# A change to a kernel

A Trainium2 kernel in Tile. Each change is traced through the code before it is run; then its result is given, and at the end why.

## The inputs

From the reference program:

~~~python
kernel_name = 'mk_cond_seq_d2_seqx_r2_c47fb6'
~~~

The reference program's inputs, by name, type and shape:

~~~text
x: float32 [32, 128, 512]
cond_1024: float32 [32, 512]
mask_BxS_bk0: bool [32, 128]
L0_cond_ada_w: float32 [512, 1536]
L0_cond_ada_b: float32 [1536]
L0_cond_ssm_w1: float32 [512, 512]
L0_cond_ssm_b1: float32 [512]
L0_cond_ssm_w2: float32 [512, 512]
L0_cond_ssm_b2: float32 [512]
L0_cond_bwd_w1: float32 [512, 512]
L0_cond_bwd_b1: float32 [512]
L0_cond_bwd_w2: float32 [512, 512]
L0_cond_bwd_b2: float32 [512]
L0_cond_ffada_w: float32 [512, 1536]
L0_cond_ffada_b: float32 [1536]
L0_cond_ff_w1: float32 [512, 1024]
L0_cond_ff_b1: float32 [1024]
L0_cond_ff_w2: float32 [1024, 512]
L0_cond_ff_b2: float32 [512]
L1_cond_ln1_w: float32 [512]
L1_cond_ln1_b: float32 [512]
L1_cond_ln2_w: float32 [512]
L1_cond_ln2_b: float32 [512]
L1_cond_wq: float32 [512, 512]
L1_cond_bq: float32 [512]
L1_cond_wk: float32 [512, 512]
L1_cond_bk: float32 [512]
L1_cond_wv: float32 [512, 512]
L1_cond_bv: float32 [512]
L1_cond_wo: float32 [512, 512]
L1_cond_bo: float32 [512]
L1_cond_wt_attn: float32 [512, 1024]
L1_cond_bt_attn: float32 [1024]
L1_cond_wt_ffn: float32 [512, 1024]
L1_cond_bt_ffn: float32 [1024]
L1_cond_w1: float32 [512, 2048]
L1_cond_b1: float32 [2048]
L1_cond_w2: float32 [2048, 512]
L1_cond_b2: float32 [512]
~~~

## The kernel

This version passes the check below.

~~~python
import math
from contextlib import ExitStack
import concourse.bass as bass
import concourse.tile as tile
from concourse import mybir
from concourse.masks import make_identity
from concourse._compat import with_exitstack
F32 = mybir.dt.float32
FPR = mybir.dt.float32r
I32 = mybir.dt.int32
BF16 = mybir.dt.bfloat16
U8 = mybir.dt.uint8
U32 = mybir.dt.uint32
AF = mybir.ActivationFunctionType
ALU = mybir.AluOpType
AX = mybir.AxisListType
PSUM = bass.MemoryType.PSUM
DRAM = bass.MemoryType.DRAM
B, S, D = 32, 128, 512
NH, HD = 16, 32
LAG = 2
NOSLOT = 8192.0
@with_exitstack
def tile_kernel(ctx: ExitStack, tc: tile.TileContext, a: dict, out: bass.AP):
    nc = tc.nc
    P = 128
    cp = ctx.enter_context(tc.tile_pool(name="const", bufs=1))
    wp = ctx.enter_context(tc.tile_pool(name="w", bufs=40))
    rawp = ctx.enter_context(tc.tile_pool(name="raw", bufs=4))
    xp = ctx.enter_context(tc.tile_pool(name="x", bufs=8))
    sp = ctx.enter_context(tc.tile_pool(name="tmp", bufs=2))
    sm = ctx.enter_context(tc.tile_pool(name="small", bufs=3))
    dp = ctx.enter_context(tc.tile_pool(name="dram", bufs=1, space=DRAM))
    psy = ctx.enter_context(tc.tile_pool(name="psy", bufs=4, space=PSUM))
    psh = ctx.enter_context(tc.tile_pool(name="psh", bufs=2, space=PSUM))
    pst = ctx.enter_context(tc.tile_pool(name="pst", bufs=2, space=PSUM))
    uid = [0]
    def nm(s):
        uid[0] += 1
        return f"{s}_{uid[0]}"
    x_src = [a["x"][b] for b in range(B)]
    def load_x(src, b):
        t = xp.tile([P, D], F32, tag="x", name=nm("x"))
        nc.sync.dma_start(t, src[b])
        return t
    ident = cp.tile([P, P], F32, name="ident")
    make_identity(nc, ident)
    cond = sp.tile([P, D], F32, tag="xh", name="cond")
    nc.sync.dma_start(cond[:B, :], a["cond_1024"])
    abc = tc.alloc_tile_pool(name="abc", bufs=1, reuse_waits="tile")
    mrow = abc.tile([B, P // 4], I32, name="mrow")
    nc.scalar.dma_start(mrow, a["mask_BxS_bk0"])
    mrowf = sm.tile([B, P], F32, tag="mrowf", name="mrowf", bufs=1)
    nc.vector.tensor_copy(mrowf, mrow.bitcast(U8))
    ones = abc.tile([P, P], F32, name="ones")
    nc.vector.memset(ones, 1.0)
    upper = abc.tile([P, P], F32, name="upper")
    nc.gpsimd.affine_select(upper, ones, pattern=[[1, P]], compare_op=ALU.is_ge, fill=0.0, base=0,
                            channel_multiplier=-1)
    upper_s = abc.tile([B, B], F32, name="upper_s")
    nc.gpsimd.affine_select(upper_s, ones[:B, :B], pattern=[[1, B]], compare_op=ALU.is_ge, fill=0.0, base=-1,
                            channel_multiplier=-1)
    iota_i = sp.tile([P, 4, P], I32, tag="nf", name="iota_i", bufs=3)[:, 0, :]
    nc.gpsimd.iota(iota_i, pattern=[[1, P]], base=0, channel_multiplier=0)
    iota128 = abc.tile([P, P], F32, name="iota128")
    nc.vector.tensor_copy(iota128, iota_i)
    seg4 = abc.tile([P, 4], F32, name="seg4")
    nc.vector.tensor_copy(seg4, iota_i[:, :4])
    tok_i = abc.tile([P, 2, B], I32, name="tok_i")
    nc.gpsimd.iota(tok_i[:, 0, :], pattern=[[0, B]], base=0, channel_multiplier=1)
    nc.gpsimd.iota(tok_i[:, 1, :], pattern=[[1, B]], base=0, channel_multiplier=0)
    tok_sb = abc.tile([P, 2, B], BF16, name="tok_sb")
    nc.vector.tensor_copy(tok_sb, tok_i)
    vec_rows = [
        ("L0_cond_ssm_b1", 4), ("L0_cond_bwd_b1", 4), ("L0_cond_ff_b1", 8),
        ("L1_cond_bq", 4), ("L1_cond_bk", 4), ("L1_cond_b1", 16),
        ("L1_cond_ln1_w", 4), ("L1_cond_ln1_b", 4), ("L1_cond_ln2_w", 4), ("L1_cond_ln2_b", 4),
    ]
    COL = {}
    nvec = 0
    for name, n in vec_rows:
        COL[name] = nvec
        nvec += n
    cols = cp.tile([P, nvec], F32, name="cols")
    def load_vecs():
        vrow = sp.tile([P, D], F32, tag="xh", name="vrow")[:, :P]
        for name, n in vec_rows:
            nc.sync.dma_start(vrow[COL[name] : COL[name] + n, :], a[name].rearrange("(n p) -> n p", p=P))
        pt = pst.tile([P, 4, P], F32, tag="t", name=nm("pt"))
        nc.tensor.transpose(pt[:, 0, :nvec], vrow[:nvec, :], ident[:nvec, :nvec])
        nc.vector.tensor_copy(cols, pt[:, 0, :nvec])
    def row_bcast(pool, name, tag):
        t = pool.tile([P, D], F32, tag=tag, name=nm("row"), bufs=1)
        nc.sync.dma_start(t, a[name].unsqueeze(0).to_broadcast([P, D]))
        return t
    sil = sp.tile([P, D], F32, tag="xh", name="sil")
    nc.scalar.activation(sil[:B, :], cond[:B, :], AF.Silu)
    sT = cp.tile([P, 4, B], F32, name="sT")
    tT = cp.tile([P, 4, B], F32, name="tT")
    for src, dst in ((sil, sT), (cond, tT)):
        pt = pst.tile([P, 4, P], F32, tag="t", name=nm("pt"))
        for c in range(4):
            nc.tensor.transpose(pt[:, c, :B], src[:B, c * P : (c + 1) * P], ident[:B, :B])
        nc.vector.tensor_copy(dst, pt[:, :, :B])
    last_load = [None]
    def load_raw(src, kc, pool=None, tag="raw"):
        t = (pool or rawp).tile([P, D], F32, tag=tag, name=nm("raw"))
        last_load[0] = nc.sync.dma_start(t, src[kc * P : (kc + 1) * P, :])
        return t
    def ada(parts, pool=None, tag="raw", cols=True):
        n = len(parts)
        brow = sp.tile([P, D], F32, tag="xh", name=nm("brow"))
        for j, (wn, bn, lt, cb) in enumerate(parts):
            nc.sync.dma_start(
                brow[32 * j : 32 * j + 32, :],
                a[bn][cb * D : (cb + 1) * D].unsqueeze(0).to_broadcast([32, D]),
            )
        ps = psh.tile([P, D], F32, tag="h", name=nm("ada"))
        for j, (wn, bn, lt, cb) in enumerate(parts):
            for kc in range(4):
                raw = load_raw(a[wn][:, cb * D : (cb + 1) * D], kc, pool, tag)
                nc.tensor.matmul(
                    ps[32 * j : 32 * j + 32, :], lt[:, kc, :], raw,
                    start=(kc == 0), stop=(kc == 3), tile_position=(0, 32 * j),
                )
        emb = sp.tile([P, D], F32, tag="o", name=nm("emb"), bufs=3)
        nc.vector.tensor_tensor(emb[: 32 * n, :], ps[: 32 * n, :], brow[: 32 * n, :], ALU.add)
        if not cols:
            return emb
        pt = pst.tile([P, 4, P], F32, tag="t", name=nm("pt"))
        for c in range(4):
            nc.tensor.transpose(
                pt[:, c, : 32 * n], emb[: 32 * n, c * P : (c + 1) * P], ident[: 32 * n, : 32 * n]
            )
        return emb, pt
    def l0_ada(wn, bn, key):
        emb, pt = ada([(wn, bn, sT, 1), (wn, bn, sT, 0), (wn, bn, sT, 2)])
        sc = cp.tile([P, 4, B], F32, name="sc" + key)
        sh = cp.tile([P, 4, B], F32, name="sh" + key)
        nc.vector.tensor_scalar_add(sc, pt[:, :, 0:32], 1.0)
        nc.vector.tensor_copy(sh, pt[:, :, 32:64])
        g = dp.tile([B, D], F32, name="gate" + key)
        nc.sync.dma_start(g, emb[64:96, :])
        return sc, sh, g
    def l1_ada():
        emb, pt = ada([
            ("L1_cond_wt_attn", "L1_cond_bt_attn", tT, 0), ("L1_cond_wt_attn", "L1_cond_bt_attn", tT, 1),
            ("L1_cond_wt_ffn", "L1_cond_bt_ffn", tT, 0), ("L1_cond_wt_ffn", "L1_cond_bt_ffn", tT, 1),
        ])
        res = []
        for i, (wn, bn) in enumerate((("L1_cond_ln1_w", "L1_cond_ln1_b"), ("L1_cond_ln2_w", "L1_cond_ln2_b"))):
            sc1 = sm.tile([P, 4, B], F32, tag="sc1", name=nm("sc1"), bufs=2)
            nc.vector.tensor_scalar_add(sc1, pt[:, :, 64 * i + 32 : 64 * i + 64], 1.0)
            sc = cp.tile([P, 4, B], F32, name=f"scL{i}")
            sh = cp.tile([P, 4, B], F32, name=f"shL{i}")
            wcol = cols[:, COL[wn] : COL[wn] + 4].unsqueeze(2).to_broadcast([P, 4, B])
            bcol = cols[:, COL[bn] : COL[bn] + 4].unsqueeze(2).to_broadcast([P, 4, B])
            nc.vector.tensor_tensor(sc, sc1, wcol, ALU.mult)
            nc.vector.tensor_tensor(sc1, sc1, bcol, ALU.mult)
            nc.vector.tensor_tensor(sh, sc1, pt[:, :, 64 * i : 64 * i + 32], ALU.add)
            res.append((sc, sh))
        return res
    def prep(src, pool=None, tag="w", eng=None):
        pool = pool or wp
        res = []
        def gen():
            for kc in range(4):
                raw = load_raw(src, kc)
                hi = pool.tile([P, D], FPR, tag=tag, name=nm("whi"))
                lo = pool.tile([P, D], FPR, tag=tag, name=nm("wlo"))
                nc.scalar.copy(hi, raw)
                (eng or nc.vector).tensor_tensor(lo, raw, hi.bitcast(F32), ALU.subtract)
                res.append((hi, lo))
                yield
        return res, gen()
    def run(g):
        for _ in g:
            pass
    def ln_stats(xs, eps):
        n = len(xs)
        st = sm.tile([P, n, 6], F32, tag=f"st{n}", name=nm("st"))
        mv = sm.tile([P, n, 2], F32, tag=f"mv{n}", name=nm("mv"))
        for i in range(n):
            nc.vector.bn_stats(st[:, i, :], xs[i])
            nc.vector.bn_aggr(mv[:, i, :], st[:, i, :])
        v = sm.tile([P, n], F32, tag=f"v{n}", name=nm("v"))
        nc.vector.tensor_scalar_add(v, mv[:, :, 1], eps)
        nmean = sm.tile([P, n], F32, tag=f"nm{n}", name=nm("nmean"))
        nc.vector.tensor_scalar_mul(nmean, mv[:, :, 0], -1.0)
        yi = sm.tile([P, n], I32, tag=f"yi{n}", name=nm("yi"))
        y = yi.bitcast(F32)
        w = sm.tile([P, n], F32, tag=f"nw{n}", name=nm("nw"))
        nc.vector.tensor_scalar(yi, v.bitcast(I32), 1, None, ALU.logical_shift_right)
        nc.vector.tensor_scalar(yi, yi, -1, 0x5F3759DF, ALU.mult, ALU.add)
        for _ in range(3):
            nc.vector.tensor_tensor(w, y, y, ALU.mult)
            nc.vector.scalar_tensor_tensor(w, w, -0.5, v, ALU.mult, ALU.mult)
            nc.vector.scalar_tensor_tensor(y, w, 1.5, y, ALU.add, ALU.mult)
        return nmean, y
    def ln(xs, b0, sc, sh, eps, nh, nl):
        n = len(xs)
        nmean, y = ln_stats(xs, eps)
        yield
        for i in range(n):
            b = b0 + i
            xh = sp.tile([P, D], F32, tag="xh", name=nm("xh"))
            nc.gpsimd.tensor_scalar(xh, xs[i], nmean[:, i : i + 1], y[:, i : i + 1], ALU.add, ALU.mult)
            pt = pst.tile([P, 4, P], F32, tag="t", name=nm("pt"))
            for c in range(4):
                nc.tensor.transpose(pt[:, c, :], xh[:, c * P : (c + 1) * P], ident)
            nf = sp.tile([P, 4, P], F32, tag="nf", name=nm("nf"), bufs=3)
            for c in range(4):
                nc.scalar.activation(
                    nf[:, c, :], pt[:, c, :], AF.Identity, scale=sc[:, c, b : b + 1], bias=sh[:, c, b : b + 1]
                )
            tok = slice(i * P, (i + 1) * P)
            nc.vector.tensor_copy(nh[:, :, tok], nf)
            nc.vector.tensor_tensor(nl[:, :, tok], nf, nh[:, :, tok].bitcast(F32), ALU.subtract)
            yield
    def mlp(hp, TB, nh, nl, w1, w2, nmc, gelu, bcol, hooks):
        nb = TB // P
        ys = [psy.tile([P, D], F32, tag="y", name=nm("y")) for _ in range(nb)]
        hs = {}
        for m in range(nmc + LAG):
            if m < nmc:
                ph = psh.tile([P, TB], F32, tag="h", name=nm("ph"))
                u, ms = w1[m // 4], slice((m % 4) * P, (m % 4) * P + P)
                n = 0
                for kc in range(4):
                    whi, wlo = u[kc]
                    for l, rr in ((whi, nh), (whi, nl), (wlo, nh)):
                        nc.tensor.matmul(ph, l[:, ms], rr[:, kc, :], start=(n == 0), stop=(n == 11))
                        n += 1
                g = hp.tile([P, TB], F32, tag="g", name=nm("g"), bufs=2)
                nc.scalar.activation(g, ph, gelu, bias=cols[:, bcol[m] : bcol[m] + 1])
                gh = hp.tile([P, TB], FPR, tag="gh", name=nm("gh"), bufs=4)
                gl = hp.tile([P, TB], FPR, tag="gl", name=nm("gl"), bufs=4)
                nc.vector.tensor_copy(gh, g)
                nc.vector.tensor_tensor(gl, g, gh.bitcast(F32), ALU.subtract)
                hs[m] = (gh, gl)
            done = [m - LAG] if LAG <= m < nmc else list(range(nmc - LAG, nmc)) if m == nmc else []
            for bi in range(nb):
                tok = slice(bi * P, bi * P + P)
                for mm in done:
                    gh, gl = hs[mm]
                    whi, wlo = w2[mm // 4][mm % 4]
                    nc.tensor.matmul(ys[bi], gh[:, tok], whi, start=(mm == 0), stop=False)
                    nc.tensor.matmul(ys[bi], gh[:, tok], wlo, start=False, stop=False)
                    nc.tensor.matmul(ys[bi], gl[:, tok], whi, start=False, stop=(mm == nmc - 1))
            for h in hooks.get(m, ()):
                h()
        return ys
    def store(dst, t):
        nc.sync.dma_start(dst, t)
    def colrange(name, n):
        return list(range(COL[name], COL[name] + n))
    abn = tc.alloc_tile_pool(name="abn", bufs=2, reuse_waits="tile")
    abh = tc.alloc_tile_pool(name="abh", bufs=2, reuse_waits="tile")
    def new_n(pool, TB):
        return (
            pool.tile([P, 4, TB], FPR, tag="nh", name=nm("nh")),
            pool.tile([P, 4, TB], FPR, tag="nl", name=nm("nl")),
        )
    emb = ada([("L0_cond_ada_w", "L0_cond_ada_b", sT, j) for j in (1, 0, 2)], wp, "w", cols=False)
    nc.vector.tensor_scalar_add(emb[0:32, :], emb[0:32, :], 1.0)
    scale_A = dp.tile([B, D], F32, name="scale_A")
    shift_A = dp.tile([B, D], F32, name="shift_A")
    gate_A = dp.tile([B, D], F32, name="gate_A")
    nc.sync.dma_start(scale_A, emb[0:32, :])
    nc.sync.dma_start(shift_A, emb[32:64, :])
    nc.sync.dma_start(gate_A, emb[64:96, :])
    pt = pst.tile([P, 4, P], F32, tag="t", name=nm("pt"))
    nc.tensor.transpose(pt[:, 1, :B], mrowf, ident[:B, :B])
    mcol = abc.tile([P, B], F32, name="mcol")
    nc.vector.tensor_copy(mcol, pt[:, 1, :B])
    rtot = sm.tile([B, 1], F32, tag="rtot", name="rtot", bufs=1)
    nc.vector.tensor_reduce(rtot, mrowf, AX.X, ALU.add)
    rtb = sp.tile([P, D], F32, tag="xh", name="rtb")[:B, :P]
    nc.vector.tensor_copy(rtb, rtot.to_broadcast([B, P]))
    pp = psh.tile([P, D], F32, tag="h", name=nm("pos"))
    nc.tensor.matmul(pp[:, :B], upper, mcol, start=True, stop=False)
    nc.tensor.matmul(pp[:, :B], rtb, upper_s, start=False, stop=True)
    pn = psh.tile([P, D], F32, tag="h", name=nm("cnt"))
    nc.tensor.matmul(pn[:, :1], rtb, ones[:B, :1], start=True, stop=True)
    cnt = abc.tile([P, 1], I32, name="cnt")
    nc.vector.tensor_copy(cnt, pn[:, :1])
    slot = abc.tile([P, B], F32, name="slot")
    nc.vector.tensor_scalar_add(slot, pp[:, :B], -1.0 - NOSLOT)
    nc.vector.tensor_tensor(slot, slot, mcol, ALU.mult)
    nc.vector.tensor_scalar_add(slot, slot, NOSLOT)
    slot_i = abc.tile([P, B], I32, name="slot_i")
    nc.vector.tensor_copy(slot_i, slot)
    part_i = sm.tile([P, 2, B], I32, tag="part_i", name="part_i", bufs=1)
    nc.vector.tensor_scalar(part_i[:, 0, :], slot_i, 127, None, ALU.bitwise_and)
    nc.vector.tensor_scalar(part_i[:, 1, :], slot_i, 7, None, ALU.logical_shift_right)
    part = abc.tile([P, 2, B], F32, name="part")
    nc.vector.tensor_copy(part, part_i)
    def token_list():
        rh = sm.tile([P, B, 3, 4], BF16, tag="rh", name=nm("rh"), bufs=1)
        nc.vector.tensor_tensor(
            rh[:, :, 2, :], part[:, 1, :].unsqueeze(2).to_broadcast([P, B, 4]),
            seg4.unsqueeze(1).to_broadcast([P, B, 4]), ALU.is_equal)
        for k in range(2):
            nc.vector.tensor_tensor(
                rh[:, :, k, :], rh[:, :, 2, :], tok_sb[:, k, :].unsqueeze(2).to_broadcast([P, B, 4]), ALU.mult)
        pl = psh.tile([P, D], F32, tag="h", name=nm("pl"))
        for q in range(4):
            oh = sp.tile([P, 8, P], BF16, tag="nf", name=nm("onehot"), bufs=3)
            nc.vector.tensor_tensor(
                oh, iota128.unsqueeze(1).to_broadcast([P, 8, P]),
                part[:, 0, 8 * q : 8 * q + 8].unsqueeze(2).to_broadcast([P, 8, P]), ALU.is_equal)
            for k in range(8):
                b = 8 * q + k
                nc.tensor.matmul(pl[:, :12], oh[:, k, :], rh[:, b, :, :], start=(b == 0), stop=(b == B - 1))
        idf = sm.tile([P, 4], F32, tag="idf", name=nm("idf"), bufs=2)
        nc.vector.tensor_scalar_mul(idf, pl[:, 4:8], float(P))
        nc.vector.tensor_tensor(idf, pl[:, 0:4], idf, ALU.add)
        ids = sm.tile([P, 4], I32, tag="ids", name=nm("ids"), bufs=2)
        nc.vector.tensor_copy(ids, idf)
        bids = sm.tile([P, 4], I32, tag="bids", name=nm("bids"), bufs=2)
        nc.vector.tensor_copy(bids, pl[:, 4:8])
        sf = sm.tile([P, 4], F32, tag="sf", name=nm("sf"), bufs=2)
        nc.vector.tensor_scalar(sf, pl[:, 8:12], -NOSLOT, NOSLOT, ALU.mult, ALU.add)
        nc.vector.tensor_tensor(sf, sf, idf, ALU.add)
        sids = sm.tile([P, 4], I32, tag="sids", name=nm("sids"), bufs=2)
        nc.vector.tensor_copy(sids, sf)
        return ids.bitcast(U32), bids.bitcast(U32), sids.bitcast(U32)
    def gather(dst, src, idx, n):
        return nc.gpsimd.indirect_dma_start(
            out=dst, out_offset=None, in_=src, in_offset=bass.IndirectOffsetOnAxis(ap=idx, axis=0),
            bounds_check=n - 1, oob_is_err=False)
    x_flat = a["x"].rearrange("b s d -> (b s) d")
    x1 = dp.tile([B * S, D], F32, name="x1")
    def gather_x(ids):
        xs = []
        for i in range(4):
            t = xp.tile([P, D], F32, tag="x", name=nm("xg"))
            w = gather(t, x_flat, ids[:, i : i + 1], B * S)
            xs.append(t)
        return xs, w
    def sel_norm(xs, xg, bids, nh, nl):
        n = 4
        nmean, rstd = ln_stats(xs, 1e-6)
        for i in range(n):
            E = []
            for src, tag in ((scale_A, "gh"), (shift_A, "gl")):
                t = abh.tile([P, D], F32, tag=tag, name=nm("E"), bufs=4)
                with tc.issue_after(xg.ins):
                    last = gather(t, src, bids[:, i : i + 1], B)
                E.append(t)
            xh = sp.tile([P, D], F32, tag="xh", name=nm("xh"))
            nc.vector.tensor_scalar(xh, xs[i], nmean[:, i : i + 1], rstd[:, i : i + 1], ALU.add, ALU.mult)
            nc.vector.tensor_tensor(xh, xh, E[0], ALU.mult)
            nc.vector.tensor_tensor(xh, xh, E[1], ALU.add)
            pt = pst.tile([P, 4, P], F32, tag="t", name=nm("pt"))
            for c in range(4):
                nc.tensor.transpose(pt[:, c, :], xh[:, c * P : (c + 1) * P], ident)
            tok = slice(i * P, (i + 1) * P)
            nc.scalar.copy(nh[:, :, tok], pt)
            nc.vector.tensor_tensor(nl[:, :, tok], pt, nh[:, :, tok].bitcast(F32), ALU.subtract)
        return last
    def sel_mlp(nh, nl, xs, bids, sids, hooks):
        Gs = []
        for i in range(4):
            G = abh.tile([P, D], F32, tag="G", name=nm("G"), bufs=4)
            gather(G, gate_A, bids[:, i : i + 1], B)
            Gs.append(G)
        for i in range(4):
            gr = sp.tile([P, D], F32, tag="o", name=nm("gr"), bufs=3)
            nc.gpsimd.tensor_tensor(gr, Gs[i], rowA, ALU.mult)
            nc.gpsimd.tensor_tensor(xs[i], xs[i], gr, ALU.add)
        ys = mlp(abh, 512, nh, nl, [wA["ssm_w1"], wA["bwd_w1"]], [wA["ssm_w2"], wA["bwd_w2"]], 8, AF.Gelu,
                 colrange("L0_cond_ssm_b1", 4) + colrange("L0_cond_bwd_b1", 4), hooks)
        ws = []
        for i in range(4):
            nc.vector.tensor_tensor(ys[i], ys[i], Gs[i], ALU.mult)
            t = sp.tile([P, D], F32, tag="o", name=nm("o"), bufs=3)
            nc.vector.tensor_tensor(t, ys[i], xs[i], ALU.add)
            w = nc.gpsimd.indirect_dma_start(
                out=x1[:, :], out_offset=bass.IndirectOffsetOnAxis(ap=sids[:, i : i + 1], axis=0), in_=t,
                in_offset=None, bounds_check=B * S - 1, oob_is_err=False)
            for w0 in ws:
                tc.declare_no_dep(w.ins, w0.ins, reason="the rows of different slots are different")
            ws.append(w)
        return ws
    ids0, bids0, sids0 = token_list()
    xs0, xg0 = gather_x(ids0)
    wA = {}
    for k in ("ssm_w1", "ssm_w2", "bwd_w1", "bwd_w2"):
        wA[k], g = prep(a["L0_cond_" + k], eng=nc.gpsimd if k.endswith("w2") else None)
        run(g)
        if k == "ssm_w1":
            load_vecs()
    rowA = row_bcast(abh, "L0_cond_ssm_b2", "rowA")
    rowA2 = row_bcast(abh, "L0_cond_bwd_b2", "rowB")
    nc.vector.tensor_tensor(rowA, rowA, rowA2, ALU.add)
    rowB = row_bcast(abh, "L0_cond_ff_b2", "rowB")
    nA = new_n(abn, 512)
    eg = sel_norm(xs0, xg0, bids0, *nA)
    SYNC = mybir.DependencyInfo(mybir.DependencyClass.Sync, mybir.DependencyReason.DATA)
    with tc.issue_after(last_load[0].ins):
        for k in range(8):
            w = nc.sync.dma_start(x1[k * 512 : (k + 1) * 512, :], x_flat[k * 512 : (k + 1) * 512, :])
            tc.add_manual_dep(w.ins, eg.ins.name, SYNC, reason="after the loads that the first layer waits for")
    x2 = [dp.tile([P, D], F32, name=f"x2_{b}") for b in range(B)]
    x3 = [dp.tile([P, D], F32, name=f"x3_{b}") for b in range(B)]
    adas = {}
    def unitsB():
        return [a["L0_cond_ff_w1"][:, 0:512], a["L0_cond_ff_w2"][0:512, :],
                a["L0_cond_ff_w1"][:, 512:1024], a["L0_cond_ff_w2"][512:1024, :]]
    def unitsC():
        return [a["L1_cond_" + k] for k in ("wq", "wk", "wv", "wo")]
    def unitsD():
        r = []
        for u in range(4):
            r.append(a["L1_cond_w1"][:, u * 512 : (u + 1) * 512])
            r.append(a["L1_cond_w2"][u * 512 : (u + 1) * 512, :])
        return r
    wB, wC, wD = [], [], []
    uB, uC, uD = unitsB(), unitsC(), unitsD()
    def prep_into(lst, src, pool=None, tag="w"):
        def f():
            res, g = prep(src, pool, tag)
            lst.append(res)
            run(g)
        return f
    hooks = {
        0: [lambda: adas.__setitem__("B", l0_ada("L0_cond_ffada_w", "L0_cond_ffada_b", "B"))],
        1: [prep_into(wB, uB[0])],
        4: [prep_into(wB, uB[1])],
        4 + LAG: [prep_into(wB, uB[2])],
        8: [prep_into(wB, uB[3])],
    }
    scat = sel_mlp(*nA, xs0, bids0, sids0, hooks)
    n_sel = nc.values_load(cnt[0:1, 0:1], min_val=0, max_val=B * S,
                           skip_runtime_bounds_check_because="a count of 4096 mask entries")
    with tc.For_i(512, n_sel, 512) :
        nc.vector.tensor_scalar_add(seg4, seg4, 4.0)
        idsL, bidsL, sidsL = token_list()
        xsL, xgL = gather_x(idsL)
        nL = new_n(abn, 512)
        sel_norm(xsL, xgL, bidsL, *nL)
        for w in sel_mlp(*nL, xsL, bidsL, sidsL, {}):
            for w0 in scat:
                tc.declare_no_dep(w.ins, w0.ins, reason="the rows of different slots are different")
    def load_x1(b):
        t = xp.tile([P, D], F32, tag="x", name=nm("x"))
        ld = nc.sync.dma_start(t, x1[b * P : (b + 1) * P, :])
        for w in scat:
            tc.add_manual_dep(ld.ins, w.ins.name, SYNC, reason="the rows of the selected tokens")
        return t
    x_cur = [load_x1(i) for i in range(4)]
    n_cur = new_n(abn, 512)
    for k in range(4):
        tok = slice(k * P, k * P + P)
        run(ln(x_cur[k : k + 1], k, adas["B"][0], adas["B"][1], 1e-6, n_cur[0][:, :, tok], n_cur[1][:, :, tok]))
    x_next = [load_x1(4 + i) for i in range(4)]
    for i in range(8):
        hooks = {}
        def add(m, f):
            hooks.setdefault(m, []).append(f)
        if i == 1:
            add(1, lambda: adas.__setitem__("L1", l1_ada()))
        if i == 3:
            add(2, prep_into(wC, uC[0]))
        if i == 7:
            add(4, prep_into(wC, uC[1]))
            add(4 + LAG, prep_into(wC, uC[2]))
            add(8, prep_into(wC, uC[3]))
        if i < 7:
            nn, xs = new_n(abn, 512), x_next
            g = ln(xs, (i + 1) * 4, adas["B"][0], adas["B"][1], 1e-6, *nn)
            for m in (1, 4, 5, 6, 7):
                add(m, lambda g=g: next(g, None))
        Gs = []
        for bi in range(4):
            G = abh.tile([P, D], F32, tag="G", name=nm("G"), bufs=4)
            nc.sync.dma_start(G, adas["B"][2][i * 4 + bi : i * 4 + bi + 1, :].to_broadcast([P, D]))
            Gs.append(G)
        ys = mlp(abh, 512, *n_cur, [wB[0], wB[2]], [wB[1], wB[3]], 8, AF.Gelu_apprx_tanh,
                 colrange("L0_cond_ff_b1", 8), hooks)
        for bi in range(4):
            t = sp.tile([P, D], F32, tag="o", name=nm("o"), bufs=3)
            nc.vector.tensor_tensor(t, ys[bi], rowB, ALU.add)
            nc.vector.tensor_tensor(t, t, Gs[bi], ALU.mult)
            nc.gpsimd.tensor_tensor(t, t, x_cur[bi], ALU.add)
            store(x2[i * 4 + bi], t)
        if i < 7:
            n_cur, x_cur = nn, xs
            if i < 6:
                x_next = [load_x1((i + 2) * 4 + k) for k in range(4)]
    abh.release()
    abn.release()
    abc.release()
    cpool = tc.alloc_tile_pool(name="cpool", bufs=2, reuse_waits="tile")
    scC, shC = adas["L1"][0]
    scD, shD = adas["L1"][1]
    bvr = row_bcast(cpool, "L1_cond_bv", "bvr")
    bor = row_bcast(cpool, "L1_cond_bo", "bor")
    SCALE = 1.0 / math.sqrt(HD)
    NB2 = B // 2
    xc, nC, q_, k_, v_, o_ = {}, {}, {}, {}, {}, {}
    def ln2(src, i, cp_, pool, sc, sh, store_n, store_x):
        if cp_ == 0:
            store_n[i] = new_n(pool, 256)
            store_x[i] = []
        b = 2 * i + cp_
        x_t = load_x(src, b)
        store_x[i].append(x_t)
        nh, nl = store_n[i]
        tok = slice(cp_ * P, cp_ * P + P)
        run(ln([x_t], b, sc, sh, 1e-5, nh[:, :, tok], nl[:, :, tok]))
    def qkv_half(i, h):
        if h == 0:
            q_[i] = cpool.tile([P, 4, 256], F32, tag="q", name=nm("q"))
            k_[i] = cpool.tile([P, 4, 256], F32, tag="k", name=nm("k"))
            v_[i] = []
        nh, nl = nC[i]
        for wu, bn, dst in ((wC[0], "L1_cond_bq", q_[i]), (wC[1], "L1_cond_bk", k_[i])):
            ph = psh.tile([P, 2, 256], F32, tag="h", name=nm("ph"))
            for cc in range(2):
                c = 2 * h + cc
                n = 0
                for kc in range(4):
                    whi, wlo = wu[kc]
                    for l, rr in ((whi, nh), (whi, nl), (wlo, nh)):
                        nc.tensor.matmul(ph[:, cc, :], l[:, c * P : (c + 1) * P], rr[:, kc, :],
                                         start=(n == 0), stop=(n == 11))
                        n += 1
                nc.vector.tensor_scalar(dst[:, c, :], ph[:, cc, :], cols[:, COL[bn] + c : COL[bn] + c + 1], None,
                                        ALU.add)
        ph = psh.tile([P, D], F32, tag="h", name=nm("ph"))
        tok = slice(h * P, h * P + P)
        n = 0
        for kc in range(4):
            whi, wlo = wC[2][kc]
            for l, rr in ((nh, whi), (nh, wlo), (nl, whi)):
                nc.tensor.matmul(ph, l[:, kc, tok], rr, start=(n == 0), stop=(n == 11))
                n += 1
        v = cpool.tile([P, D], F32, tag="v", name=nm("v"), bufs=5)
        nc.vector.tensor_tensor(v, ph, bvr, ALU.add)
        v_[i].append(v)
    def scores(i, h):
        Ss = [psy.tile([P, 4, P], F32, tag="y", name=nm("S")) for _ in range(4)]
        for cc in range(2):
            c = 2 * h + cc
            for b in range(2):
                tok = slice(b * P, b * P + P)
                for j in range(4):
                    js = slice(32 * j, 32 * j + 32)
                    nc.tensor.matmul(Ss[j][:, cc * 2 + b, :], q_[i][js, c, tok], k_[i][js, c, tok],
                                     start=True, stop=True, tile_position=(32 * j, 0))
        p = cpool.tile([P, 4, 4, P], F32, tag="p", name=nm("p"), bufs=2)
        mx = sm.tile([P, 4, 4], F32, tag="mx", name=nm("mx"))
        ss = sm.tile([P, 4, 4], F32, tag="ss", name=nm("ss"))
        for j in range(4):
            nc.vector.tensor_reduce(mx[:, j, :], Ss[j], AX.X, ALU.max)
            nc.vector.tensor_scalar_mul(mx[:, j, :], mx[:, j, :], -SCALE)
            for cb in range(4):
                nc.scalar.activation(p[:, j, cb, :], Ss[j][:, cb, :], AF.Exp, bias=mx[:, j, cb : cb + 1],
                                     scale=SCALE, accum_out=ss[:, j, cb : cb + 1])
            nc.vector.reciprocal(ss[:, j, :], ss[:, j, :])
            nc.gpsimd.tensor_tensor(p[:, j, :, :], p[:, j, :, :],
                                    ss[:, j, :].unsqueeze(2).to_broadcast([P, 4, P]), ALU.mult)
        return p
    def av(i, h, p):
        if h == 0:
            o_[i] = (cpool.tile([P, 4, 256], FPR, tag="oh", name=nm("oh"), bufs=1),
                     cpool.tile([P, 4, 256], FPR, tag="ol", name=nm("ol"), bufs=1))
        oh, ol = o_[i]
        pa = psh.tile([P, 4, P], F32, tag="h", name=nm("pa"))
        for cc in range(2):
            for b in range(2):
                cb = cc * 2 + b
                pt = pst.tile([P, 4, P], F32, tag="t", name=nm("pt"))
                for j in range(4):
                    nc.tensor.transpose(pt[:, j, :], p[:, j, cb, :], ident)
                pT = sp.tile([P, 4, P], F32, tag="nf", name=nm("pT"), bufs=3)
                if b == 0:
                    nc.scalar.copy(pT, pt)
                else:
                    nc.vector.tensor_copy(pT, pt)
                for j in range(4):
                    hd = 4 * (2 * h + cc) + j
                    nc.tensor.matmul(pa[32 * j : 32 * j + 32, cb, :], v_[i][b][:, hd * HD : hd * HD + HD],
                                     pT[:, j, :], start=True, stop=True, tile_position=(0, 32 * j))
        ohs = oh[:, 2 * h : 2 * h + 2, :].rearrange("p c t -> p (c t)")
        ols = ol[:, 2 * h : 2 * h + 2, :].rearrange("p c t -> p (c t)")
        paf = pa.rearrange("p c t -> p (c t)")
        nc.scalar.copy(ohs, paf)
        nc.vector.tensor_tensor(ols, paf, ohs.bitcast(F32), ALU.subtract)
    def oproj(i):
        oh, ol = o_.pop(i)
        for b in range(2):
            tok = slice(b * P, b * P + P)
            ph = psh.tile([P, D], F32, tag="h", name=nm("ph"))
            n = 0
            for kc in range(4):
                whi, wlo = wC[3][kc]
                for l, rr in ((oh, whi), (oh, wlo), (ol, whi)):
                    nc.tensor.matmul(ph, l[:, kc, tok], rr, start=(n == 0), stop=(n == 11))
                    n += 1
            t = sp.tile([P, D], F32, tag="o", name=nm("o"), bufs=3)
            nc.vector.tensor_tensor(t, ph, bor, ALU.add)
            nc.gpsimd.tensor_tensor(t, t, xc[i][b], ALU.add)
            store(x3[2 * i + b], t)
    for cp_ in range(2):
        ln2(x2, 0, cp_, cpool, scC, shC, nC, xc)
    for h in range(2):
        qkv_half(0, h)
    for cp_ in range(2):
        ln2(x2, 1, cp_, cpool, scC, shC, nC, xc)
    pend = None
    for i in range(NB2):
        for h in range(2):
            p = scores(i, h)
            if i + 1 < NB2:
                qkv_half(i + 1, h)
            if i + 2 < NB2:
                ln2(x2, i + 2, h, cpool, scC, shC, nC, xc)
            if pend is not None:
                av(*pend)
                if pend[1] == 1:
                    oproj(pend[0])
            pend = (i, h, p)
            if (i, h) == (8, 0):
                prep_into(wD, uD[0])()
            if (i, h) == (NB2 - 1, 0):
                prep_into(wD, uD[1])()
                prep_into(wD, uD[2])()
            if (i, h) == (NB2 - 1, 1):
                prep_into(wD, uD[3])()
    av(*pend)
    oproj(pend[0])
    prep_into(wD, uD[4])()
    cpool.release()
    dn = tc.alloc_tile_pool(name="dpool", bufs=2, reuse_waits="tile")
    nD, xd = {}, {}
    b2r = row_bcast(dn, "L1_cond_b2", "b2r")
    for cp_ in range(2):
        ln2(x3, 0, cp_, dn, scD, shD, nD, xd)
    wx = []
    for u in range(5, 8):
        pool = tc.alloc_tile_pool(name=f"wx{u}", bufs=8, reuse_waits="tile")
        wx.append(pool)
        prep_into(wD, uD[u], pool, "w")()
    for i in range(NB2):
        hooks = {}
        if i + 1 < NB2:
            hooks[2] = [lambda: ln2(x3, i + 1, 0, dn, scD, shD, nD, xd)]
            hooks[6] = [lambda: ln2(x3, i + 1, 1, dn, scD, shD, nD, xd)]
        ys = mlp(dn, 256, *nD[i], [wD[0], wD[2], wD[4], wD[6]], [wD[1], wD[3], wD[5], wD[7]], 16, AF.Gelu,
                 colrange("L1_cond_b1", 16), hooks)
        for bi in range(2):
            t = sp.tile([P, D], F32, tag="o", name=nm("o"), bufs=3)
            nc.vector.tensor_tensor(t, ys[bi], b2r, ALU.add)
            nc.gpsimd.tensor_tensor(t, t, xd[i][bi], ALU.add)
            store(out[2 * i + bi], t)
    for pool in reversed(wx):
        pool.release()
    dn.release()
_INS = [
    "x", "cond_1024", "mask_BxS_bk0",
    "L0_cond_ada_w", "L0_cond_ada_b", "L0_cond_ssm_w1", "L0_cond_ssm_b1", "L0_cond_ssm_w2", "L0_cond_ssm_b2",
    "L0_cond_bwd_w1", "L0_cond_bwd_b1", "L0_cond_bwd_w2", "L0_cond_bwd_b2", "L0_cond_ffada_w", "L0_cond_ffada_b",
    "L0_cond_ff_w1", "L0_cond_ff_b1", "L0_cond_ff_w2", "L0_cond_ff_b2",
    "L1_cond_ln1_w", "L1_cond_ln1_b", "L1_cond_ln2_w", "L1_cond_ln2_b", "L1_cond_wq", "L1_cond_bq",
    "L1_cond_wk", "L1_cond_bk", "L1_cond_wv", "L1_cond_bv", "L1_cond_wo", "L1_cond_bo",
    "L1_cond_wt_attn", "L1_cond_bt_attn", "L1_cond_wt_ffn", "L1_cond_bt_ffn",
    "L1_cond_w1", "L1_cond_b1", "L1_cond_w2", "L1_cond_b2",
]
def kernel(**inputs):
    import numpy as _np
    import concourse.bacc as _bacc
    from concourse.bass_utils import run_bass_kernel_spmd as _run
    nc = _bacc.Bacc("TRN2", target_bir_lowering=False, num_devices=1)
    arrays, args = {}, {}
    for name in _INS:
        v = _np.ascontiguousarray(inputs[name])
        if v.dtype == _np.bool_:
            v = v.view(_np.int32)
        arrays[f"in_{name}_dram"] = v
        args[name] = nc.dram_tensor(
            f"in_{name}_dram", v.shape, mybir.dt.from_np(v.dtype), kind="ExternalInput"
        ).ap()
    out = nc.dram_tensor("out_0_dram", (B, S, D), F32, kind="ExternalOutput").ap()
    with tile.TileContext(nc, schedule_with_timeline_sim=True) as tc:
        tile_kernel(tc, args, out)
    r = _run(nc, [arrays], core_ids=[0])
    return r.results[0]["out_0_dram"]
~~~

## The check

Each version is built for the chip and then run in the instruction-level simulator with its race detector on. The run must end, and the outputs must be finite and agree with the reference within bounds. A version can fail by a data race, a semaphore race, a deadlock, NaN or inf, wrong values, a read of memory that it has not written, or a refusal by the build. The simulator fills memory that was never written with NaN and refuses most reads of bytes that still belong to an earlier tile. Tile gives a tile its slot at its first write; tiles of one tag take their slots in the order in which the code first writes them, while other ready work may be reordered; a deadlock over slots is found when the kernel is built.

## Change 1, to the kernel above

~~~diff
--- before.py
+++ after.py
@@ -346,7 +346,7 @@
             for src, tag in ((scale_A, "gh"), (shift_A, "gl")):
                 t = abh.tile([P, D], F32, tag=tag, name=nm("E"), bufs=4)
                 with tc.issue_after(xg.ins):
-                    last = gather(t, src, bids[:, i : i + 1], B)
+                    gather(t, src, bids[:, i : i + 1], B)
                 E.append(t)
             xh = sp.tile([P, D], F32, tag="xh", name=nm("xh"))
             nc.vector.tensor_scalar(xh, xs[i], nmean[:, i : i + 1], rstd[:, i : i + 1], ALU.add, ALU.mult)
@@ -358,7 +358,6 @@
             tok = slice(i * P, (i + 1) * P)
             nc.scalar.copy(nh[:, :, tok], pt)
             nc.vector.tensor_tensor(nl[:, :, tok], pt, nh[:, :, tok].bitcast(F32), ALU.subtract)
-        return last
     def sel_mlp(nh, nl, xs, bids, sids, hooks):
         Gs = []
         for i in range(4):
@@ -396,12 +395,12 @@
     nc.vector.tensor_tensor(rowA, rowA, rowA2, ALU.add)
     rowB = row_bcast(abh, "L0_cond_ff_b2", "rowB")
     nA = new_n(abn, 512)
-    eg = sel_norm(xs0, xg0, bids0, *nA)
+    sel_norm(xs0, xg0, bids0, *nA)
     SYNC = mybir.DependencyInfo(mybir.DependencyClass.Sync, mybir.DependencyReason.DATA)
-    with tc.issue_after(last_load[0].ins):
-        for k in range(8):
-            w = nc.sync.dma_start(x1[k * 512 : (k + 1) * 512, :], x_flat[k * 512 : (k + 1) * 512, :])
-            tc.add_manual_dep(w.ins, eg.ins.name, SYNC, reason="after the loads that the first layer waits for")
+    def copy_x(m):
+        with tc.issue_after(last_load[0].ins):
+            for k in (2 * m - 2, 2 * m - 1):
+                nc.sync.dma_start(x1[k * 256 : (k + 1) * 256, :], x_flat[k * 256 : (k + 1) * 256, :])
     x2 = [dp.tile([P, D], F32, name=f"x2_{b}") for b in range(B)]
     x3 = [dp.tile([P, D], F32, name=f"x3_{b}") for b in range(B)]
     adas = {}
@@ -424,13 +423,11 @@
             lst.append(res)
             run(g)
         return f
-    hooks = {
-        0: [lambda: adas.__setitem__("B", l0_ada("L0_cond_ffada_w", "L0_cond_ffada_b", "B"))],
-        1: [prep_into(wB, uB[0])],
-        4: [prep_into(wB, uB[1])],
-        4 + LAG: [prep_into(wB, uB[2])],
-        8: [prep_into(wB, uB[3])],
-    }
+    hooks = {m: [lambda m=m: copy_x(m)] for m in range(1, 9)}
+    hooks[0] = [lambda: adas.__setitem__("B", l0_ada("L0_cond_ffada_w", "L0_cond_ffada_b", "B"))]
+    hooks[1].append(prep_into(wB, uB[0]))
+    hooks[4].append(prep_into(wB, uB[1]))
+    hooks[4 + LAG].append(prep_into(wB, uB[2]))
     scat = sel_mlp(*nA, xs0, bids0, sids0, hooks)
     n_sel = nc.values_load(cnt[0:1, 0:1], min_val=0, max_val=B * S,
                            skip_runtime_bounds_check_because="a count of 4096 mask entries")
@@ -454,6 +451,7 @@
     for k in range(4):
         tok = slice(k * P, k * P + P)
         run(ln(x_cur[k : k + 1], k, adas["B"][0], adas["B"][1], 1e-6, n_cur[0][:, :, tok], n_cur[1][:, :, tok]))
+    prep_into(wB, uB[3])()
     x_next = [load_x1(4 + i) for i in range(4)]
     for i in range(8):
         hooks = {}
~~~

### Trace

1. The diff, hunk by hunk.
- `sel_norm`: the name `last` and `return last` go. The gathers into tags "gh"/"gl" stay.
- Top level: `eg = sel_norm(...)` becomes a bare call. The eight 512-row copies x to x1, with a Sync edge on `eg`, become `copy_x(m)`: two 256-row copies under `issue_after(last_load[0].ins)`.
- `hooks`: `copy_x(m)` at m = 1..8. The preps of uB[0], uB[1], uB[2] are appended at 1, 4, 6, and the prep of uB[3] leaves m = 8.
- After the four `ln` runs of `x_cur`: `prep_into(wB, uB[3])()`. Tags "raw" and "w".

2. Coverage of x1. For m = 1, k is 0 and 1, rows 0..511. For m = 4, k is 6 and 7, rows 1536..2047. For m = 8, k is 14 and 15, rows 3584..4095. `mlp` runs `range(nmc + LAG)` = 0..9, so every hook from 0 to 8 is called. `m=m` binds the loop value. All 4096 rows are written once, in disjoint pieces.

3. The removed wait. The edge on `eg` only delayed the copies after a gather from scale_A/shift_A into "gh"/"gl" tiles, so no bytes of x1 hung on it. `last` had no other reader: the call in the loop ignores the result. The order between copy and scatter comes from Tile's tracking. The scatter names `out=x1[:, :]`, traced after `mlp` returns and thus after every hook, so each scatter depends on all sixteen copies as a write after a write. `declare_no_dep` lifts only scatter against scatter.

4. The order of wB. uB[0], uB[1], uB[2] are appended in the first `mlp`, and uB[3] before the i loop. So `[wB[0], wB[2]]` and `[wB[1], wB[3]]` hold the right weights when `mlp` first indexes them.

5. What does `last_load[0]` name at each call? The call reads it when the hook runs, not when the dict is made.
- m = 1: `copy_x` stands first in the list, so it is the last load of `l0_ada` at hook 0.
- m = 2, 3, 4: the kc = 3 load of uB[0] (at 4 the copy again precedes the prep).
- m = 5, 6: the kc = 3 load of uB[1].
- m = 7, 8: the kc = 3 load of uB[2].
Both that load and the copies are on `nc.sync`, so the block gives each copy an edge that places it behind that load in the sync queue.

6. Can those loads be issued before the scatters? Count tag "w", `bufs=40`. The first `ada` puts 12 raw tiles there, which are released after its matmuls. Each `prep` takes 4 × 2 = 8 tiles. wA holds 4 × 8 = 32. All of wA is read again by `sel_mlp` inside `tc.For_i(512, n_sel, 512)`, so none of these 32 slots is released until the loop is done. uB[0] takes 8 more: 32 + 8 = 40, which is full. The first `whi` of uB[1] is the 41st live tile and has to wait for a wA release, hence for the loop.

7. In the passing version this is harmless. Nothing the loop needs depends on uB[1] or later, so their preps can be placed behind the loop. The copies there hung on the last load of wA (`bwd_w2`), whose w slots were available.

8. Tag "raw", `rawp` with `bufs=4`. The 4 raws of uB[0] are freed by its `nc.scalar.copy(hi, raw)` and the subtraction, which have slots. Then the 4 raws of uB[1] can be loaded, so the copies at m = 5, 6 can go. These 4 raws are released only after their `hi` and `lo` have been written, and those wait for w slots. So all four raw slots remain held by uB[1].

9. The loads of uB[2] therefore cannot get a raw slot: even its kc = 0 load waits for `hi` of uB[1] kc = 0, and its kc = 3 load for kc = 3. The copies of m = 7 and 8 (rows 3072..4095) stand behind that kc = 3 load.

10. Does something allow these copies to come after the loop? The scatters of the first `sel_mlp` write x1 and depend on all copies. The scatters in the loop body also write `x1[:, :]` after the copies in trace order; their `declare_no_dep` names only `scat`. So the loop needs the copies too. The chain closes: loop scatter → copies m = 7, 8 → uB[2] kc = 3 load → raw slot of uB[1] → `whi`/`wlo` of uB[1] → w slot of wA → last read of wA in the loop → loop. The runtime trip count does not matter, since the loop is traced whatever n_sel is.

11. Is there another store of slots? `prep_into(wB, uB[1])` passes `pool=None`, so `wp`; `load_raw(src, kc)` in `prep` takes no pool, so `rawp`. The 12 early `ada` tiles are already counted as released. Nothing relieves the count.

12. Remaining place: the moved uB[3] prep comes after the loop in trace order, with wA free by then. Its raws follow uB[2]'s in tag order. It adds nothing to the cycle. Operands are plain DRAM-to-DRAM copies with 256 × 512 fp32 on both sides, as legal in form as the earlier 512-row ones.

13. Weighing. Coverage, order with the scatters and weight order hold. The edge from the late copies to uB[2]'s last load makes a cycle over the "w" and "raw" slots that no schedule avoids, and it is met when the kernel is built, before any value is computed. The forecast is a deadlock.

Verdict before the run: it deadlocks (chance of passing: 6 in 100).

### Result

The version deadlocked.

~~~text
DeadlockException: Deadlock detected!
Tile raw_192_913 (needed by I-914, InstDMACopy from kernel.py::108) is waiting for a slot of tag 'raw' of pool 'raw' (bufs=4); all of that tag's slots are held by raw_172_823, raw_175_829, raw_178_835, raw_181_841.
Tile whi_173_825 (needed by I-827, InstTensorCopy from kernel.py::171) is waiting for a slot of tag 'w' of pool 'w' (bufs=40); all of that tag's slots are held by whi_149_702, whi_152_708, whi_155_714, whi_158_720, whi_37_290, whi_40_296, whi_43_302, whi_46_308, whi_50_328, whi_53_334, whi_56_340, whi_59_346, whi_62_352, whi_65_358, whi_68_364, whi_71_370, whi_74_376, whi_77_382, whi_80_388, whi_83_394, wlo_150_703, wlo_153_709, wlo_156_715, wlo_159_721, wlo_38_291, wlo_41_297, wlo_44_303, wlo_47_309, wlo_51_329, wlo_54_335, wlo_57_341, wlo_60_347, wlo_63_353, wlo_66_359, wlo_69_365, wlo_72_37 [cut]
Tile o_211_1015 (needed by I-1016, InstTensorTensor from kernel.py::377) is waiting for a slot of tag 'o' of pool 'tmp' (bufs=3); all of that tag's slots are held by o_208_997, o_209_1003, o_210_1009.
If the tiles on a line above must be live at the same time, raise bufs= for their tag or give some of them another tag.
  line 685, in kernel: with tile.TileContext(nc, schedule_with_timeline_sim=True) as tc:
~~~

## Trying a fix

Steps 6 and 8 to 10 found it: `raw_192_913` is `uB[2]`'s load, `raw_172_823` to `raw_181_841` are `uB[1]`'s four raws, `whi_173_825` its `hi`. `o_211_1015` shows the stalled scatters. The "w" line is cut. Copies 7 and 8 need an earlier anchor.

~~~diff
--- before.py
+++ after.py
@@ -428,5 +428,5 @@
     hooks[1].append(prep_into(wB, uB[0]))
     hooks[4].append(prep_into(wB, uB[1]))
-    hooks[4 + LAG].append(prep_into(wB, uB[2]))
+    hooks[8].append(prep_into(wB, uB[2]))
     scat = sel_mlp(*nA, xs0, bids0, sids0, hooks)
     n_sel = nc.values_load(cnt[0:1, 0:1], min_val=0, max_val=B * S,
~~~

`copy_x(8)` stands before the prep in hook 8, so copies 5 to 8 now follow the kc = 3 load of `uB[1]`. That load needs only the raws of `uB[0]`, whose eight "w" tiles make 32 + 8 = 40. The order of `wB` holds, and `uB[1]` to `uB[3]` can finish after the loop. A semaphore race among the sixteen copies, hidden by the deadlock, remains the main risk; a pass is likely. Chance of passing: 82 in 100.

The patched version passed the check.

The run confirms that with `uB[2]`'s prep in `hooks[8]` the slots suffice and no race shows among the sixteen copies; the patched version was not run on a chip. The patch cures the fault. It gives up the place of that prep at m = 6 and the anchor of the copies of m = 7 and 8 on `uB[2]`; the rest of the change stays.

## Why change 1 failed

The rule comes from the message, where a tile waits while all slots of its tag are held, and from the code's edges: work that must precede the release of a slot cannot be ordered behind a load that waits for that release. In the passing kernel the same preps stood in hooks, but its copies were ordered behind the last `bwd_w2` load, so `uB[1]` and `uB[2]` could wait without holding up x1.

On a chip. The build stops while the instructions are being ordered, so no program exists and nothing reaches a chip.

The trace in hindsight. Steps 5, 6, 8 and 9 decided it, and they hold. The message does not name the copies, whose place follows from the code.

Step 10 closes the chain through the loop's scatters. The message shows the stop one stage earlier, at the scatters of the first `sel_mlp`: tag "o" has 3 slots and four `t` tiles are written. Step 10 names those scatters' dependence on all copies but not this tag; the cause is the same. It says that the loop scatters' `declare_no_dep` names only `scat`; the one inside `sel_mlp` also lifts the loop's scatters against each other, which leaves their dependence on the copies as it was.

The patched version bears the count out: the copies of m = 7 and 8 can be placed behind `uB[1]`'s last load.

To carry over. When work is ordered behind a load, check that the load can get its slot without waiting for anything that depends on that work. Where the load is found through a name that changes, such as "the last load" read inside hooks, work out which load it is at each call.
